# A change to a kernel

A Trainium2 kernel in raw Bass. Each change is traced through the code before it is run; then its result is given, and at the end why.

## The inputs

From the reference program:

~~~python
kernel_name = 'mk_adaln_ffn_d4_seqx_r8_ae2f1e'
~~~

The reference program's inputs, by name, type and shape:

~~~text
x: float32 [128, 32, 512]
cond_128: float32 [128, 128]
fside_S_0: float32 [32]
L0_cond_W0: float32 [128, 128]
L0_cond_b0: float32 [128]
L0_cond_W1: float32 [128, 128]
L0_cond_b1: float32 [128]
L0_cond_W2: float32 [128, 8]
L0_cond_b2: float32 [8]
L0_cond_weight: float32 [8, 32, 32, 1]
L0_cond_bias_k: float32 [8, 32]
L0_ffn_W_base: float32 [512, 512]
L0_ffn_b_base: float32 [512]
L0_ffn_W_gate: float32 [8, 512]
L0_ffn_A: float32 [8, 16, 512]
L0_ffn_B: float32 [8, 512, 16]
L1_cond_weight: float32 [32, 8, 9]
L1_cond_c_weight: float32 [32, 128]
L1_ffn_W_base: float32 [512, 512]
L1_ffn_b_base: float32 [512]
L1_ffn_W_router: float32 [8, 512]
L1_ffn_A_stack: float32 [8, 16, 512]
L1_ffn_B_stack: float32 [8, 512, 16]
L2_cond_W0: float32 [128, 128]
L2_cond_b0: float32 [128]
L2_cond_W1: float32 [128, 128]
L2_cond_b1: float32 [128]
L2_cond_W2: float32 [128, 8]
L2_cond_b2: float32 [8]
L2_cond_weight: float32 [8, 32, 32, 1]
L2_cond_bias_k: float32 [8, 32]
L2_ffn_rmsnorm_weight: float32 [512]
L2_ffn_Wg: float32 [1376, 512]
L2_ffn_Wu: float32 [1376, 512]
L2_ffn_Wd: float32 [512, 1376]
L3_cond_W0: float32 [128, 128]
L3_cond_b0: float32 [128]
L3_cond_W1: float32 [128, 128]
L3_cond_b1: float32 [128]
L3_cond_W2: float32 [128, 8]
L3_cond_b2: float32 [8]
L3_cond_weight: float32 [8, 32, 32, 1]
L3_cond_bias_k: float32 [8, 32]
L3_ffn_base_W: float32 [512, 512]
L3_ffn_base_b: float32 [512]
L3_ffn_router_W: float32 [15, 512]
L3_ffn_router_b: float32 [15]
L3_ffn_A: float32 [8, 16, 512]
L3_ffn_B: float32 [8, 512, 16]
L3_ffn_expert_map: int32 [15]
~~~

## The kernel

This version passes the check below. Parts that the changes do not touch are left out, as marked.

~~~python
import concourse.bass as bass
from concourse import mybir
from contextlib import ExitStack
P = 128
SAMPLES, CH, H = 128, 32, 512
ROWS = SAMPLES * CH
TILES = ROWS // P
SPT = P // CH
KH = H // P
EXPERTS, RANK = 8, 16
ER = EXPERTS * RANK
ROUTED = 15
INNER = 1376
ICH = 344
NCH = INNER // ICH
IK = (INNER + P - 1) // P
ILAST = INNER - (IK - 1) * P
PH = 4
NJ = H // PH
TAPS = 9
OFFSET = 2.0 ** 14
MAGIC = 1.5 * 2.0 ** 23 + OFFSET
QMAX = 127.0
NLOG = {0: EXPERTS, 1: EXPERTS, 3: ROUTED}
PADLOG = {0: 8, 1: 8, 3: 16}
NHL = {l: ER + PADLOG[l] for l in (0, 1, 3)}
NW = {l: H + NHL[l] for l in (0, 1, 3)}
SCALING = {0: 1.0, 1: 2.0, 3: 2.0}
MLPS = (0, 2, 3)
MLPW = 2 * P + EXPERTS + 2
AGG = CH * CH
FIRST_LOOP, LAST_LOOP = 6, 30
STEPS = TILES + 4
GUK = (2 * INNER + P - 1) // P
GU_LAST = 2 * INNER - (GUK - 1) * P
UNITS = GUK + KH
GROUPS = GUK // 2 + KH
QSETS, QPARTS = 4, 3
WSLOTS = 3
FILLS = {0: 6, 1: 6, 2: 5}
FIRST_FILL = {0: 0, 1: 6, 2: 12}
assert GROUPS == 15
PIECES0, PIECES = KH + 1, 3 * (KH + 1) + 1
RT, RT3 = 12, 13
def fill(i, place, quantise, split=None):
    if isinstance(i.at, int) and place <= FILLS.get(i.at, 0):
        n = FIRST_FILL[i.at] + place - 1
        quantise(n)
        if split and n and PIECES0 + n - 1 < PIECES:
            split(PIECES0 + n - 1)
class Tile:
    def __init__(self, base, off, known=None):
        self.base, self.off, self.par, self.known = base, off, off % 2, known or {}
        self.at = base + off if isinstance(base, int) else self.value(1, 0)
    def value(self, mult, add):
        key = (mult, mult * self.off + add)
        if key in self.known:
            return self.known[key]
        return self.base * mult + key[1]
    def back(self, n):
        return Tile(self.base, self.off - n, self.known)
    def live(self):
        return not isinstance(self.at, int) or 0 <= self.at < TILES
def after(eng, sem, tile, per=1, step=None):
    if isinstance(tile.at, int):
        assert tile.at < TILES
        if tile.at < 0:
            return
    eng.wait_ge(sem, tile.value(per, per if step is None else step))
def landed(eng, sems, tile):
    if isinstance(tile.at, int) and tile.at < 0:
        return
    eng.wait_ge(sems[tile.par], tile.value(8, 16 - 8 * tile.par))
def after_last(eng, *uses):
    for sem, tile in uses:
        if tile.live():
            return after(eng, sem, tile)
def at(ap, tile, n=1):
    return ap[bass.ds(tile.value(n, 0), n)]
def build(nc, d):
    fp32, bf16, fp32r = mybir.dt.float32, mybir.dt.bfloat16, mybir.dt.float32r
    i16, i32, u32 = mybir.dt.int16, mybir.dt.int32, mybir.dt.uint32
    ALU, ACT, AX = mybir.AluOpType, mybir.ActivationFunctionType, mybir.AxisListType
    ctx = ExitStack()
    with ctx:
        def sb(name, shape, dt=fp32):
            return ctx.enter_context(nc.sbuf_tensor(name, shape, dt))
        def sem(name):
            return ctx.enter_context(nc.semaphore(name))
        agg_dram = {l: nc.dram_tensor(f"agg{l}", (TILES, P, CH), fp32, kind="Internal").ap() for l in MLPS}
        aggb_dram = {l: nc.dram_tensor(f"aggb{l}", (TILES, P), fp32, kind="Internal").ap() for l in MLPS}
        scales_dram = nc.dram_tensor("scales", (1, (GUK + KH) * P), fp32, kind="Internal").ap()
        w_both = {l: sb(f"w{l}_both", [P, 2, KH, NW[l]], fp32r) for l in (0, 1, 3)}
        w_hi, w_lo = ({l: w_both[l][:, part] for l in (0, 1, 3)} for part in range(2))
        b_hi = {l: sb(f"b{l}_hi", [P, H], fp32r) for l in (0, 1, 3)}
        b_lo = {l: sb(f"b{l}_lo", [P, H], fp32r) for l in (0, 1, 3)}
        conv_hi, conv_lo = sb("conv_hi", [P, 3, P], fp32r), sb("conv_lo", [P, 3, P], fp32r)
        wgu = sb("wgu", [P, KH, 2 * INNER], bf16)
        wd = sb("wd", [P, IK, H], bf16)
        wgu_s = sb("wgu_s", [P, 2 * INNER])
        wd_s = sb("wd_s", [P, H])
        bias = {l: sb(f"bias{l}", [P, H]) for l in (0, 1, 3)}
        rmsw = sb("rmsw", [P, H])
        conv_bias = sb("conv_bias", [P, SAMPLES])
        cond_bias = sb("cond_bias", [P, 3, TILES])
        ident, ident_b = sb("ident", [P, P]), sb("ident_b", [P, P], bf16)
        blocks = sb("blocks", [P, SPT, CH])
        iota_i, iota = sb("iota_i", [P, EXPERTS], i32), sb("iota", [P, EXPERTS])
        router_b = sb("router_b", [P, ROUTED])
        map_i, map_f = sb("map_i", [P, ROUTED], i32), sb("map_f", [P, ROUTED])
        member = sb("member", [P, EXPERTS, ROUTED])
        neg_half, warmed = sb("neg_half", [P, 1]), sb("warmed", [P, 1])
        x0, x1, x2 = ([sb(f"x{n}_{b}", [P, H]) for b in range(2)] for n in range(3))
        xs_hi = {l: sb(f"xs{l}_hi", [P, H], fp32r) for l in MLPS}
        xs_lo = {l: sb(f"xs{l}_lo", [P, H], fp32r) for l in MLPS}
        aw = {l: [sb(f"aw{l}_{b}", [P, CH]) for b in range(2)] for l in MLPS}
        bd = sb("bd", [P, SPT, CH])
        bd_hi = {l: sb(f"bd{l}_hi", [P, P], fp32r) for l in MLPS}
        bd_lo = {l: sb(f"bd{l}_lo", [P, P], fp32r) for l in MLPS}
        cset_hi = [sb(f"c_hi_{b}", [P, KH, P], fp32r) for b in range(2)]
        cset_lo = [sb(f"c_lo_{b}", [P, KH, P], fp32r) for b in range(2)]
        c_hi = {0: cset_hi[0], 1: cset_hi[0], 3: cset_hi[1]}
        c_lo = {0: cset_lo[0], 1: cset_lo[0], 3: cset_lo[1]}
        c0_full = sb("c0_full", [P, H])
        xt = sb("xt", [P, SPT, PH, CH])
        xp_hi = sb("xp_hi", [P, SPT, NJ + 2], fp32r)
        xp_lo = sb("xp_lo", [P, SPT, NJ + 2], fp32r)
        cz = c0_full
        cw = sb("cw", [P, H])
        q_t = sb("q_t", [P, KH, P], bf16)
        q2_t = sb("q2_t", [P, IK, P], bf16)
        small, hidden, hw = sb("small", [P, max(NHL.values())]), sb("hidden", [P, ER]), sb("hw", [P, ER])
        hwt_hi = {l: sb(f"hwt{l}_hi", [P, P], fp32r) for l in (0, 1, 3)}
        hwt_lo = {l: sb(f"hwt{l}_lo", [P, P], fp32r) for l in (0, 1, 3)}
        lg = {l: sb(f"lg{l}", [P, PADLOG[l]]) for l in (0, 1, 3)}
        ls = {l: sb(f"ls{l}", [P, PADLOG[l]]) for l in (0, 1, 3)}
        ex = {l: sb(f"ex{l}", [P, PADLOG[l]]) for l in (0, 1, 3)}
        top = {l: sb(f"top{l}", [P, 8]) for l in (0, 1, 3)}
        top_i = {l: sb(f"top_i{l}", [P, 8], u32) for l in (0, 1)}
        top_f = {l: sb(f"top_f{l}", [P, 8]) for l in (0, 1)}
        kept = {l: sb(f"kept{l}", [P, PADLOG[l]]) for l in (0, 1, 3)}
        kept2 = {l: sb(f"kept2{l}", [P, PADLOG[l]]) for l in (0, 1, 3)}
        picked = sb("picked", [P, EXPERTS, ROUTED])
        rsum = {l: sb(f"rsum{l}", [P, 1]) for l in (0, 1, 3)}
        rinv = {l: sb(f"rinv{l}", [P, 1]) for l in (0, 1, 3)}
        route = {l: sb(f"route{l}", [P, EXPERTS]) for l in (0, 1, 3)}
        ss, ms, rms, am, sinv, scl = (sb(n, [P, 1]) for n in ("ss", "ms", "rms", "am", "sinv", "scl"))
        s1 = [sb(f"s1_{b}", [P, 1]) for b in range(2)]
        s2 = [sb(f"s2_{b}", [P, 1]) for b in range(2)]
        bias_col = {l: [sb(f"bias_col{l}_{b}", [P, 1]) for b in range(2)] for l in MLPS}
        s1q = [sb(f"s1q_{b}", [P, 1]) for b in range(2)]
        am4, am2, s2r, s2inv = sb("am4", [P, NCH]), sb("am2", [P, 1]), sb("s2r", [P, 1]), sb("s2inv", [P, 1])
        gu = sb("gu", [P, 2, 2, ICH])
        gu_flat = gu[:, :, :, :].rearrange("p b a n -> p (b a n)")
        wslot = [gu_flat[:, b * 2 * ICH:(b + 1) * 2 * ICH] for b in range(2)]
        wslot = [gu_flat[:, b * 2 * ICH:(b + 1) * 2 * ICH] for b in range(2)]
        wslot.append(q2_t[:, :, :].rearrange("p k n -> p (k n)").bitcast(fp32))
        late = sb("late", [P, INNER + 3 * H])
        hh = late[:, 0:INNER]
        x3 = [late[:, INNER + b * H:INNER + (b + 1) * H] for b in range(2)]
        c3_full = late[:, INNER + 2 * H:INNER + 3 * H]
        qslots = [late[:, b * H:(b + 1) * H] for b in range(5)]
        qslots += [wgu_s[:, b * H:(b + 1) * H] for b in range(5)] + [wd_s[:, :], cw[:, :]]
        mixed = [[late[:, (2 * m + h) * H:(2 * m + h + 1) * H] for h in range(2)] for m in range(2)]
        mixed.append([late[:, 4 * H:5 * H], x2[0][:, :]])
        c_full = {0: c0_full[:, :], 3: c3_full}
        early = wgu[:, :, :].rearrange("p k n -> p (k n)").bitcast(fp32)
        taken = [0]
        def part(width, parts=P):
            taken[0] += width
            return early[0:parts, taken[0] - width:taken[0]]
        mlp = part(3 * MLPW).rearrange("p (m n) -> p m n", m=3)
        cond_t, ctx_w, ctx_b = part(P), part(P), sb("ctx_b", [P, 1])
        mix = [part(H, EXPERTS) for _ in range(6)]
        att_t = part(3 * P, EXPERTS).rearrange("p (m n) -> p m n", m=3)
        bias_rows = part(3 * P, TILES).rearrange("p (m n) -> p m n", m=3)
        assert taken[0] <= KH * INNER
        netb = sb("netb", [P, P])
        mixb = netb[0:EXPERTS, 0:3 * CH].rearrange("p (m n) -> p m n", m=3)
        b2row = netb[:, 3 * CH:3 * (CH + EXPERTS)].rearrange("p (m n) -> p m n", m=3)
        h1, h2 = x0[1][:, 0:3 * P], xt[:, :, :, :].rearrange("p a b c -> p (a b c)")[:, 0:3 * P]
        att, attx, atte = sb("att", [P, 3, EXPERTS]), sb("attx", [P, 3, EXPERTS]), sb("atte", [P, 3, EXPERTS])
        attm, atts, attr = sb("attm", [P, 3]), sb("atts", [P, 3]), sb("attr", [P, 3])
        aggb_sb = sb("aggb_sb", [P, 3, CH])
        wam, winv, wscale = (sb(n, [P, UNITS]) for n in ("wam", "winv", "wscale"))
        down_am = sb("down_am", [P, KH, QPARTS])
        wscale_t = netb[0:UNITS, :]
        bank = {n: ctx.enter_context(nc.psum_tensor(n, [P, H], fp32))
                for n in ("X1", "X2", "X3", "G", "U", "HB", "YA", "YB")}
        ybank = {0: bank["YA"], 1: bank["YB"], 3: bank["YA"]}
        hb = bank["HB"]
        HT = H - P
        in_mlp, in_cond, in_ctx, in_mix, in_rows, in_map = (
            sem(n) for n in ("in_mlp", "in_cond", "in_ctx", "in_mix", "in_rows", "in_map"))
        in_c2 = [sem(n) for n in ("in_c2_first", "in_c2_others")]
        in_w = [sem(f"in_w{b}") for b in range(WSLOTS)]
        in_q = [sem(f"in_q{b}") for b in range(QSETS)]
        in_scales = sem("in_scales")
        agg_out = [sem(f"agg_out{l}") for l in MLPS]
        scales_out, scales_mm, scales_ok = sem("scales_out"), sem("scales_mm"), sem("scales_ok")
        in_x0 = [sem(f"in_x0_{b}") for b in range(2)]
        in_aw = {l: [sem(f"in_aw{l}_{b}") for b in range(2)] for l in MLPS}
        out_stored = [sem(f"out_stored{b}") for b in range(2)]
        pool_const, ident_ok, blocks_ok, iota_ok, member_ok, pads_ok = (
            sem(n) for n in ("pool_const", "ident_ok", "blocks_ok", "iota_ok", "member_ok", "pads_ok"))
        net_mm, net_act, att_dve, mix_mm, ctx_mm, ctx_ok, c2_mm, c2_ok = (
            sem(n) for n in ("net_mm", "net_act", "att_dve", "mix_mm", "ctx_mm", "ctx_ok", "c2_mm", "c2_ok"))
        mix_ev = [sem(f"mix_ev{l}") for l in MLPS]
        w_hi_ok, w_lo_ok = sem("w_hi_ok"), sem("w_lo_ok")
        q_am, q_all, q_s, q_max, q_mm, q_ev = (sem(n) for n in ("q_am", "q_all", "q_s", "q_max", "q_mm", "q_ev"))
        q_scaled = [sem(n) for n in ("q_scaled_act", "q_scaled_dve")]
        hi_ok, lo_ok, bd_full, bd_hi_ok, bd_lo_ok, cond_mm = (
            {l: sem(f"{n}{l}") for l in MLPS} for n in ("xs_hi", "xs_lo", "bd_full", "bd_hi", "bd_lo", "cond_mm"))
        cf_ok, ct_mm = ({l: sem(f"{n}{l}") for l in (0, 3)} for n in ("cf_ok", "ct_mm"))
        col_ok = {l: sem(f"col_ok{l}") for l in MLPS}
        c_hi_ok, c_lo_ok, hl_mm, y_done, rt, exp_ok, hw_ok, hwt_mm, hwt_hi_ok, hwt_lo_ok, y_mm, xb_ok, x_ok = (
            {l: sem(f"{n}{l}") for l in (0, 1, 3)} for n in (
                "c_hi", "c_lo", "hl_mm", "y_done", "rt", "exp_ok", "hw_ok", "hwt_mm", "hwt_hi", "hwt_lo", "y_mm",
                "xb_ok", "x_ok"))
        t1_mm, xt_ok, t1b_mm, xp_hi_ok, xp_lo_ok, cv_mm, cz_ok, t1c_mm = (
            sem(n) for n in ("t1_mm", "xt_ok", "t1b_mm", "xp_hi", "xp_lo", "cv_mm", "cz_ok", "t1c_mm"))
        cw_ok, sq_ok, st, rms_ok, tq_mm, qt_ok = (sem(n) for n in ("cw_ok", "sq_ok", "st", "rms_ok", "tq_mm", "qt_ok"))
        am_done, rq, warm = (sem(n) for n in ("am_done", "rq", "warm"))
        g_mm, u_mm, g_ok, silu_ok, u_ok, h_ok, am_ok = (
            sem(n) for n in ("g_mm", "u_mm", "g_ok", "silu", "u_ok", "h_ok", "am_ok"))
        st2, r2_ok, tq2_mm, q2t_ok, dn_mm, x3s_ok, x3_ok = (
            sem(n) for n in ("st2", "r2_ok", "tq2_mm", "q2t_ok", "dn_mm", "x3s_ok", "x3_ok"))
        pieces = []
        for l in (0, 1, 3):
            if l == 1:
                pieces.append((d["conv_w"].rearrange("p a n -> p (a n)"),
                               conv_hi[:, :, :].rearrange("p a n -> p (a n)"),
                               conv_lo[:, :, :].rearrange("p a n -> p (a n)"), 3 * P))
            for k in range(KH):
                pieces.append((d[f"w{l}"][:, k, :], w_hi[l][:, k, :], w_lo[l][:, k, :], NW[l]))
# ... lines 236 to 238 left out
        def parts_of(g):
            slots = qslots[g % QSETS * QPARTS:]
            if g < GUK // 2:
                out = []
                for a in range(2):
                    u = 2 * g + a
                    rows = P if u < GUK - 1 else GU_LAST
                    out.append((slots[a], rows, H, d["wgu"][u * P:u * P + rows, :], u))
                return out
            j = g - GUK // 2
            return [(slots[a], P, min(H, INNER - a * H), d["wd"][j * P:(j + 1) * P, a * H:min((a + 1) * H, INNER)],
                     GUK + j) for a in range(QPARTS)]
        def part_target(g, a):
            _, rows, cols, _, u = parts_of(g)[a]
            if g < GUK // 2:
                return wgu[:, :, u * P:u * P + rows]
            return wd[:, a * KH:a * KH + cols // P, (u - GUK) * P:(u - GUK + 1) * P]
        def scaled_by_act(g):
            return 1 if g < GUK // 2 else 2
# ... lines 258 to 262 left out
        QBANKS = ("G", "U", "X3")
        MIXBANKS = (("G", "U"), ("X1", "X2"), ("HB", "X3"))
        def integers(x):
            return x.bitcast(bf16).rearrange("p (n half) -> p n half", half=2)[:, :, 0]
        def mm3(out, lh, ll, rh, rl, start, stop, **kw):
            nc.tensor.matmul(out, lh, rh, start=start, stop=False, **kw)
            nc.tensor.matmul(out, lh, rl, start=False, stop=False, **kw)
            return nc.tensor.matmul(out, ll, rh, start=False, stop=stop, **kw)
        block = ctx.enter_context(nc.Block())
        @block.sync
        def _(sp):
# ... lines 274 to 282 left out
            def piece(n):
                src, _, _, w = pieces[n]
                if n >= WSLOTS:
                    sp.wait_ge(w_hi_ok, n - WSLOTS + 1)
                    sp.wait_ge(w_lo_ok, n - WSLOTS + 1)
                sp.dma_start(wslot[n % WSLOTS][:, 0:w], src).then_inc(in_w[n % WSLOTS], 16)
            sp.dma_start(map_i[:, :], d["expert_map"].broadcast_to((P, ROUTED))).then_inc(in_map, 16)
            for n in range(WSLOTS):
# ... lines 291 to 298 left out
            def mixed_out(m, l):
                sp.wait_ge(mix_ev[m], 3)
                for h in range(2):
                    sp.dma_start(agg_dram[l].rearrange("t (s i) o -> (t s) (i o)", s=SPT)[:, h * H:(h + 1) * H],
                                 mixed[m][h]).then_inc(agg_out[m], 16)
                sp.dma_start(aggb_dram[l].rearrange("t (s o) -> (t s) o", s=SPT),
                             aggb_sb[:, m, :]).then_inc(agg_out[m], 16)
            def bias_back(m, l):
                sp.wait_ge(agg_out[m], 48)
                sp.dma_start(bias_rows[:, m, :], aggb_dram[l]).then_inc(in_c2[min(m, 1)], 16)
            def params(l, t):
                if not t.live():
                    return
                k = MLPS.index(l)
                sp.wait_ge(agg_out[k], 48)
                after(sp, bd_full[l], t.back(2))
                sp.dma_start(aw[l][t.par][:, :], at(agg_dram[l], t).rearrange("t p o -> (t p) o")).then_inc(
                    in_aw[l][t.par], 16)
            def load_next(t):
                if t.live() and not (isinstance(t.at, int) and t.at == 0):
                    after(sp, x_ok[0], t.back(2))
                    sp.dma_start(x0[t.par][:, :], at(d["x"], t, P)).then_inc(in_x0[t.par], 16)
                params(0, t)
                params(2, t.back(2))
                params(3, t.back(4))
            def store(t):
                if not t.live():
                    return
                after(sp, x_ok[3], t)
                sp.dma_start(at(d["out"], t, P), x3[t.par]).then_inc(out_stored[t.par], 16)
            def step(base, off, known=None):
                i = Tile(base, off, known)
                load_next(i.back(-1))
                store(i.back(4))
            def group(g):
                if g < QSETS:
                    for m in range(3):
                        sp.wait_ge(agg_out[m], 48)
                else:
                    sp.wait_ge(q_mm, parts_before[g - QSETS + 1])
                for slot, rows, cols, src, _ in parts_of(g):
                    sp.dma_start(slot[0:rows, 0:cols], src).then_inc(in_q[g % QSETS], 16)
# ... lines 341 to 377 left out
        def _(pool):
# ... lines 379 to 381 left out
            g.memset(neg_half[:, :], -0.5).then_inc(iota_ok, 1)
            g.iota(iota_i[:, :], [[1, EXPERTS]], base=0, channel_multiplier=0).then_inc(iota_ok, 1)
            pool.wait_ge(pool_const, 2)
            g.affine_select(out=ident[:, :], in_=ident[:, :], compare_op=ALU.not_equal, fill=1.0, base=0,
                            pattern=[[-1, P]], channel_multiplier=1).then_inc(ident_ok, 1)
            g.affine_select(out=blocks[:, :, :], in_=blocks[:, :, :], compare_op=ALU.is_ge, fill=0.0, base=0,
                            pattern=[[-CH, SPT], [0, CH]], channel_multiplier=1).then_inc(pool_const, 1)
            pool.wait_ge(pool_const, 3)
            g.affine_select(out=blocks[:, :, :], in_=blocks[:, :, :], compare_op=ALU.is_ge, fill=0.0, base=CH - 1,
                            pattern=[[CH, SPT], [0, CH]], channel_multiplier=-1).then_inc(blocks_ok, 1)
            pool.wait_ge(blocks_ok, 1)
# ... lines 393 to 408 left out
            def built_before(l, t):
                i = t.back(-{0: 0, 2: 2, 3: 4}[l])
                this = [(2, i.back(2)), (3, i.back(4)), (0, i)]
                before = [(2, i.back(3)), (3, i.back(5)), (0, i.back(1))]
                return {0: [], 3: this[2:], 2: this[1:]}[l] + before
            def low(l, t, src, hi, lo):
                if not t.live():
                    return
                after(pool, hi[1], t)
                g.tensor_tensor(lo[0], src, hi[0].bitcast(fp32), ALU.subtract).then_inc(lo[1], 1)
            def x0_low(t):
                if not t.live():
                    return
                landed(pool, in_x0, t)
                low(0, t, x0[t.par][:, :], (xs_hi[0][:, :], hi_ok[0]), (xs_lo[0][:, :], lo_ok[0]))
            def gated(c, t):
                if not t.live():
                    return
                after(pool, silu_ok, t, NCH, c + 1)
                after(pool, u_ok, t, NCH, c + 1)
                if c == 0:
                    after(pool, tq2_mm, t.back(1), 3)
                g.tensor_tensor(hh[:, c * ICH:(c + 1) * ICH], gu[:, c % 2, 1, :], gu[:, c % 2, 0, :],
                                ALU.mult).then_inc(h_ok, 1)
            def add_bias(l, t, x, readers):
                if not t.live():
                    return
                for s in readers:
                    after(pool, s, t)
                g.tensor_tensor(x, x, bias[l][:, :], ALU.add).then_inc(xb_ok[l], 1)
            def step(base, off):
                i = Tile(base, off)
                t1, t2, t3, t4 = (i.back(n) for n in (1, 2, 3, 4))
                gated(3, t3)
# ... lines 443 to 473 left out
        def _(act):
            s = nc.scalar
            def split_hi(n):
                _, hi, _, w = pieces[n]
                act.wait_ge(in_w[n % WSLOTS], 16 * (n // WSLOTS + 1))
                s.activation(hi, wslot[n % WSLOTS][:, 0:w], ACT.Copy).then_inc(w_hi_ok, 1)
            act.wait_ge(iota_ok, 2)
            act.wait_ge(in_mlp, 32)
# ... lines 482 to 502 left out
            def x0_high(t):
                if not t.live():
                    return
                landed(act, in_x0, t)
                after(act, cond_mm[0], t.back(1))
                s.activation(xs_hi[0][:, :], x0[t.par][:, :], ACT.Copy).then_inc(hi_ok[0], 1)
            def cond_out(l, t):
                if not t.live():
                    return
                after(act, cond_mm[l], t)
                after(act, col_ok[l], t)
                s.activation(c_full[l], bank["X2" if l == 0 else "X3"][:, :], ACT.Identity,
                             bias=bias_col[l][t.par][:, :]).then_inc(cf_ok[l], 1)
            def c_high(l, t):
                if not t.live():
                    return
                after(act, ct_mm[l], t)
                if l == 0:
                    after_last(act, (y_done[1], t.back(2)), (y_done[0], t.back(1)))
                else:
                    after(act, y_done[3], t.back(1))
                s.activation(c_hi[l][:, :, :].rearrange("p a b -> p (a b)"), bank["X2" if l == 0 else "X3"][:, :],
                             ACT.Copy).then_inc(c_hi_ok[l], 1)
            def exps(l, t):
                if not t.live():
                    return
                n = NLOG[l]
                if l == 3:
                    after(act, rt[3], t, RT3, 6)
                    s.activation(ex[3][:, 0:n], ls[3][:, 0:n], ACT.Exp, accum_out=rsum[3][:, :]).then_inc(exp_ok[3], 1)
                else:
                    after(act, rt[l], t, RT, 5)
                    s.activation(ex[l][:, 0:n], ls[l][:, 0:n], ACT.Exp).then_inc(exp_ok[l], 1)
            def hwt_high(l, t):
                if not t.live():
                    return
                after(act, hwt_mm[l], t)
                after(act, y_mm[l], t.back(1))
                s.activation(hwt_hi[l][:, :], hb[:, HT:HT + P], ACT.Copy).then_inc(hwt_hi_ok[l], 1)
            def silu(c, t):
                if not t.live():
                    return
                after(act, g_ok, t, NCH, c + 1)
                v = gu[:, c % 2, 0, :]
                s.activation(v, v, ACT.Silu, scale=s1[t.par][:, :]).then_inc(silu_ok, 1)
            def step(base, off):
                i = Tile(base, off)
                t1, t2, t3, t4 = (i.back(n) for n in (1, 2, 3, 4))
                cond_out(0, i)
                silu(3, t3)
                fill(i, 1, quantise, split_hi)
                hwt_high(1, t2)
                c_high(0, i)
                fill(i, 2, quantise, split_hi)
                cond_out(3, t4)
                if i.live():
# ... lines 559 to 565 left out
                if t2.live():
                    after(act, x_ok[1], t2)
                    after(act, cond_mm[2], t2.back(1))
                    s.activation(xs_hi[2][:, :], x2[t2.par][:, :], ACT.Copy).then_inc(hi_ok[2], 1)
                exps(0, i)
                fill(i, 3, quantise, split_hi)
                if t1.live():
                    after(act, t1_mm, t1)
# ... lines 574 to 576 left out
                def product_out(k):
                    after(act, tq2_mm, t3, 3, k + 1)
                    after(act, dn_mm, t3.back(1))
                    src = bank["GUG"[k]][:, :].bitcast(i16)
                    n = 4 if k < 2 else 2
                    out = q2_t[:, 4 * k:4 * k + n, :].rearrange("p a b -> p (a b)")
                    s.activation(out, src[:, 0:n * P], ACT.Identity, bias=-OFFSET).then_inc(q2t_ok, 1)
# ... lines 584 to 596 left out
                hwt_high(0, i)
                fill(i, 4, quantise, split_hi)
                if t2.live():
                    after(act, cw_ok, t2)
# ... lines 601 to 603 left out
                x0_high(i.back(-1))
                fill(i, 5, quantise, split_hi)
                exps(3, t4)
                if t2.live():
# ... lines 608 to 623 left out
                hwt_high(3, t4)
                fill(i, 6, quantise, split_hi)
                silu(1, t2)
                exps(1, t1)
                fill(i, 7, quantise, split_hi)
                silu(2, t2)
            def evacuate(g):
                for a, (_, rows, cols, _, u) in enumerate(parts_of(g)):
# ... lines 632 to 640 left out
                    ins.then_inc(q_ev, 1)
            def quantise(n):
                g = n - 1
                if 0 <= g < GROUPS:
                    act.wait_ge(q_max, g + 1)
                    for slot, rows, cols, _, u in parts_of(g)[0:scaled_by_act(g)]:
                        s.activation(slot[:, 0:cols], slot[:, 0:cols], ACT.Identity, scale=winv[:, u:u + 1],
                                     bias=MAGIC).then_inc(q_scaled[0], 1)
                if n >= 2:
                    evacuate(n - 2)
# ... lines 651 to 661 left out
        def _(dve):
            v = nc.vector
            def split_lo(n):
                _, hi, lo, w = pieces[n]
                dve.wait_ge(w_hi_ok, n + 1)
                v.tensor_tensor(lo, wslot[n % WSLOTS][:, 0:w], hi.bitcast(fp32), ALU.subtract).then_inc(w_lo_ok, 1)
            v.memset(wam[:, :], 1.0).then_inc(q_am, 1)
            for x in (xp_hi, xp_lo):
# ... lines 670 to 697 left out
            for n in range(2):
                split_lo(n)
            for m in range(3):
                dve.wait_ge(mix_mm, 3 * m + 2)
# ... lines 702 to 704 left out
            for m in range(3):
                dve.wait_ge(c2_mm, m + 1)
                v.tensor_copy(cond_bias[:, m, :], bank["X3"][:, P + m * TILES:P + (m + 1) * TILES]).then_inc(c2_ok, 1)
                if m == 0:
                    dve.wait_ge(c2_ok, 1)
                    v.tensor_copy(bias_col[0][0][:, :], cond_bias[:, 0, 0:1]).then_inc(col_ok[0], 1)
                    for n in range(2, piece_end[0]):
                        split_lo(n)
            def bias_column(l, t):
                if not t.live():
                    return
                after(dve, sq_ok if l == 2 else cf_ok[l], t.back(2))
                v.tensor_copy(bias_col[l][t.par][:, :],
                              cond_bias[:, MLPS.index(l), bass.ds(t.at, 1)]).then_inc(col_ok[l], 1)
            def c_low(l, t):
                if not t.live():
                    return
                after(dve, c_hi_ok[l], t)
                v.tensor_tensor(c_lo[l][:, :, :].rearrange("p a b -> p (a b)"), bank["X2" if l == 0 else "X3"][:, :],
                                c_hi[l][:, :, :].rearrange("p a b -> p (a b)").bitcast(fp32),
                                ALU.subtract).then_inc(c_lo_ok[l], 1)
            def small_half(l):
                n = NHL[l]
                v.tensor_copy(small[:, 0:n], hb[:, n:2 * n]).then_inc(rt[l], 1)
            def hidden_sum(l):
                v.tensor_tensor(hidden[:, :], hb[:, 0:ER], small[:, 0:ER], ALU.add).then_inc(rt[l], 1)
            def route_hidden(l, t):
                v.tensor_tensor(hw[:, :].rearrange("p (e r) -> p e r", e=EXPERTS),
                                hidden[:, :].rearrange("p (e r) -> p e r", e=EXPERTS),
                                route[l][:, :, None].broadcast_to((P, EXPERTS, RANK)), ALU.mult).then_inc(hw_ok[l], 1)
            def router01_pick(l, t):
                if not t.live():
                    return
                n = EXPERTS
                after(dve, hl_mm[l], t)
                small_half(l)
                after(dve, rt[l], t, RT, 1)
                v.tensor_tensor(lg[l][:, :], hb[:, ER:ER + n], small[:, ER:ER + n], ALU.add).then_inc(rt[l], 1)
                after(dve, rt[l], t, RT, 2)
                hidden_sum(l)
                v.max(top[l][:, :], lg[l][:, :]).then_inc(rt[l], 1)
                after(dve, rt[l], t, RT, 4)
                v.tensor_scalar(ls[l][:, :], lg[l][:, :], top[l][:, 0:1], None, ALU.subtract).then_inc(rt[l], 1)
                v.max_index(top_i[l][:, :], top[l][:, :], lg[l][:, :]).then_inc(rt[l], 1)
            def router01_weigh(l, t):
                if not t.live():
                    return
                after(dve, rt[l], t, RT, 6)
                v.tensor_copy(top_f[l][:, :], top_i[l][:, :]).then_inc(rt[l], 1)
                after(dve, rt[l], t, RT, 7)
                v.tensor_scalar(kept[l][:, :], iota[:, :], top_f[l][:, 0:1], None, ALU.is_equal).then_inc(rt[l], 1)
                after(dve, rt[l], t, RT, 8)
                v.scalar_tensor_tensor(kept2[l][:, :], iota[:, :], top_f[l][:, 1:2], kept[l][:, :],
                                       ALU.is_equal, ALU.add).then_inc(rt[l], 1)
                after(dve, rt[l], t, RT, 9)
                after(dve, exp_ok[l], t)
                v.scalar_tensor_tensor(kept[l][:, :], ex[l][:, :], 1.0, kept2[l][:, :], ALU.mult, ALU.mult,
                                       accum_out=rsum[l][:, :]).then_inc(rt[l], 1)
                after(dve, rt[l], t, RT, 10)
                v.reciprocal(rinv[l][:, :], rsum[l][:, :]).then_inc(rt[l], 1)
                after(dve, rt[l], t, RT, 11)
                v.tensor_scalar(route[l][:, :], kept[l][:, :], rinv[l][:, :], SCALING[l], ALU.mult,
                                ALU.mult).then_inc(rt[l], 1)
                after(dve, rt[l], t, RT, 12)
                route_hidden(l, t)
# ... lines 770 to 779 left out
                hidden_sum(l)
                v.max(top[l][:, :], lg[l][:, 0:n]).then_inc(rt[l], 1)
                after(dve, rt[l], t, RT3, 5)
                v.tensor_scalar(ls[l][:, 0:n], lg[l][:, 0:n], top[l][:, 0:1], None, ALU.subtract).then_inc(rt[l], 1)
                v.match_replace(kept[l][:, 0:n], top[l][:, :], lg[l][:, 0:n], -3.0e38).then_inc(rt[l], 1)
                after(dve, rt[l], t, RT3, 7)
                v.tensor_tensor(kept2[l][:, 0:n], kept[l][:, 0:n], lg[l][:, 0:n], ALU.is_lt).then_inc(rt[l], 1)
            def router3_weigh(t):
                if not t.live():
                    return
                l, n = 3, ROUTED
                after(dve, rt[l], t, RT3, 8)
                after(dve, exp_ok[l], t)
                v.tensor_tensor(kept[l][:, 0:n], kept2[l][:, 0:n], ex[l][:, 0:n], ALU.mult).then_inc(rt[l], 1)
                v.reciprocal(rinv[l][:, :], rsum[l][:, :]).then_inc(rt[l], 1)
                after(dve, rt[l], t, RT3, 9)
                v.tensor_tensor(picked[:, :, :], kept[l][:, None, 0:n].broadcast_to((P, EXPERTS, n)),
                                member[:, :, :], ALU.mult).then_inc(rt[l], 1)
                after(dve, rt[l], t, RT3, 11)
                v.tensor_reduce(top[l][:, :], picked[:, :, :], axis=AX.X, op=ALU.add).then_inc(rt[l], 1)
                after(dve, rt[l], t, RT3, 12)
                v.tensor_scalar(route[l][:, :], top[l][:, :], rinv[l][:, :], SCALING[l], ALU.mult,
                                ALU.mult).then_inc(rt[l], 1)
                after(dve, rt[l], t, RT3, 13)
                route_hidden(l, t)
            def hwt_low(l, t):
                if not t.live():
                    return
                after(dve, hwt_hi_ok[l], t)
                v.tensor_tensor(hwt_lo[l][:, :], hb[:, HT:HT + P], hwt_hi[l][:, :].bitcast(fp32),
                                ALU.subtract).then_inc(hwt_lo_ok[l], 1)
            def residual(l, t, x_in, x_out, free):
                if not t.live():
                    return
                after(dve, y_mm[l], t)
                after(dve, xb_ok[l], t)
                for sm, b in free:
                    after(dve, sm, b)
                v.tensor_tensor(x_out, ybank[l][:, :], x_in, ALU.add).then_inc(x_ok[l], 1)
            def gate_up(c, t):
                if not t.live():
                    return
                if c >= 2:
                    after(dve, h_ok, t, NCH, c - 1)
                else:
                    after(dve, h_ok, t.back(1), NCH, c + 3)
                after(dve, g_mm, t, NCH, c + 1)
                v.tensor_tensor(gu[:, c % 2, 0, :], bank["G"][:, 0:ICH], wgu_s[:, c * ICH:(c + 1) * ICH],
                                ALU.mult).then_inc(g_ok, 1)
                after(dve, u_mm, t, NCH, c + 1)
                v.tensor_tensor(gu[:, c % 2, 1, :], bank["U"][:, 0:ICH],
                                wgu_s[:, INNER + c * ICH:INNER + (c + 1) * ICH], ALU.mult).then_inc(u_ok, 1)
            def largest(c, t):
                if not t.live():
                    return
                after(dve, h_ok, t, NCH, c + 1)
                v.tensor_reduce(am4[:, c:c + 1], hh[:, c * ICH:(c + 1) * ICH], axis=AX.X, op=ALU.max,
                                apply_absolute_value=True).then_inc(am_ok, 1)
            def step(base, off):
                i = Tile(base, off)
                t1, t2, t3, t4 = (i.back(n) for n in (1, 2, 3, 4))
                hwt_low(1, t2)
                largest(3, t3)
                c_low(0, i)
                if t3.live():
                    after(dve, am_ok, t3, NCH)
                    v.tensor_reduce(am2[:, :], am4[:, :], axis=AX.X, op=ALU.max).then_inc(st2, 1)
                    after(dve, st2, t3, 4, 1)
                    v.tensor_scalar(s2[t3.par][:, :], am2[:, :], s1q[t3.par][:, :], 1e-8, ALU.mult,
                                    ALU.max).then_inc(st2, 1)
                    after(dve, st2, t3, 4, 2)
                    v.reciprocal(s2r[:, :], s2[t3.par][:, :]).then_inc(st2, 1)
                    after(dve, st2, t3, 4, 3)
                    after(dve, r2_ok, t3.back(1), 3)
                    v.tensor_tensor(s2inv[:, :], s2r[:, :], s1[t3.par][:, :], ALU.mult).then_inc(st2, 1)
                fill(i, 1, quantise, split_lo)
                fill(i, 2, quantise, split_lo)
                residual(1, t2, x1[t2.par][:, :], x2[t2.par][:, :], [(x3_ok, t2.back(2))])
                bias_column(2, t2)
                router01_pick(0, i)
                router01_weigh(0, i)
                fill(i, 3, quantise, split_lo)
                if t2.live():
                    after(dve, hi_ok[2], t2)
                    after(dve, cond_mm[2], t2.back(1))
                    v.tensor_tensor(xs_lo[2][:, :], x2[t2.par][:, :], xs_hi[2][:, :].bitcast(fp32),
                                    ALU.subtract).then_inc(lo_ok[2], 1)
                c_low(3, t4)
                hwt_low(0, i)
                fill(i, 4, quantise, split_lo)
                if t2.live():
                    after(dve, cond_mm[2], t2)
                    after(dve, col_ok[2], t2)
                    after(dve, tq_mm, t2.back(1))
                    v.scalar_tensor_tensor(cw[:, :], bank["X1"][:, :], bias_col[2][t2.par][:, :], rmsw[:, :],
                                           ALU.add, ALU.mult).then_inc(cw_ok, 1)
                    after(dve, cw_ok, t2)
                    v.tensor_reduce(am[:, :], cw[:, :], axis=AX.X, op=ALU.max,
                                    apply_absolute_value=True).then_inc(am_done, 1)
                    after(dve, sq_ok, t2)
                    after(dve, rms_ok, t2.back(1))
                    v.tensor_scalar(ms[:, :], ss[:, :], 1.0 / H, 1e-6, ALU.mult, ALU.add).then_inc(st, 1)
                if t1.live():
                    after(dve, xp_hi_ok, t1)
                    v.tensor_tensor(xp_lo[:, :, 1:1 + NJ], bank["X2"][:, :].rearrange("p (s j) -> p s j", s=SPT),
                                    xp_hi[:, :, 1:1 + NJ].bitcast(fp32), ALU.subtract).then_inc(xp_lo_ok, 1)
                if t2.live():
                    after(dve, rms_ok, t2)
                    after(dve, am_done, t2)
                    v.tensor_scalar(am[:, :], am[:, :], rms[:, :], 1.0 / QMAX, ALU.mult, ALU.mult).then_inc(st, 1)
                    after(dve, st, t2, 6, 2)
                    v.tensor_scalar(s1[t2.par][:, :], am[:, :], 1e-8, None, ALU.max).then_inc(st, 1)
                    after(dve, st, t2, 6, 3)
                    v.reciprocal(sinv[:, :], s1[t2.par][:, :]).then_inc(st, 1)
                    after(dve, st, t2, 6, 4)
                    v.tensor_tensor(scl[:, :], sinv[:, :], rms[:, :], ALU.mult).then_inc(st, 1)
                    v.tensor_scalar(s1q[t2.par][:, :], s1[t2.par][:, :], 1.0 / QMAX, None, ALU.mult).then_inc(st, 1)
                    after(dve, st, t2, 6, 6)
                    v.tensor_scalar(cw[:, :], cw[:, :], scl[:, :], MAGIC, ALU.mult, ALU.add).then_inc(rq, 1)
                if t3.live():
                    after(dve, dn_mm, t3)
                    landed(dve, out_stored, t3.back(2))
                    v.scalar_tensor_tensor(x3[t3.par], bank["X3"][:, :], s2[t3.par][:, :], wd_s[:, :], ALU.mult,
                                           ALU.mult).then_inc(x3s_ok, 1)
                residual(0, i, x0[i.par][:, :], x1[i.par][:, :], [(x_ok[1], i.back(2))])
                fill(i, 5, quantise, split_lo)
                router3_pick(t4)
                if t1.live():
                    after(dve, cv_mm, t1)
                    after(dve, t1c_mm, t1.back(1))
                    v.tensor_tensor(cz[:, :].rearrange("p (s j) -> p s j", s=SPT),
                                    bank["X2"][:, :].rearrange("p (s j) -> p s j", s=SPT),
                                    conv_bias[:, bass.ds(t1.at * SPT, SPT)][:, :, None].broadcast_to((P, SPT, NJ)),
                                    ALU.add).then_inc(cz_ok, 1)
                router3_weigh(t4)
                bias_column(0, i.back(-1))
                bias_column(3, t4.back(-1))
                if isinstance(t2.at, int) and t2.at == 0:
                    dve.wait_ge(in_scales, 32)
                gate_up(0, t2)
                hwt_low(3, t4)
                if t1.live():
                    after(dve, c_hi_ok[1], t1)
                    v.tensor_tensor(c_lo[1][:, :, :].rearrange("p r (s c) -> p s r c", s=SPT),
                                    bank["X1"][:, :].rearrange("p (s r c) -> p s r c", s=SPT, r=PH),
                                    c_hi[1][:, :, :].rearrange("p r (s c) -> p s r c", s=SPT).bitcast(fp32),
                                    ALU.subtract).then_inc(c_lo_ok[1], 1)
                fill(i, 6, quantise, split_lo)
                gate_up(1, t2)
                largest(0, t2)
                router01_pick(1, t1)
                fill(i, 7, quantise, split_lo)
                gate_up(2, t2)
                largest(1, t2)
                router01_weigh(1, t1)
                gate_up(3, t2)
                largest(2, t2)
                residual(3, t4, x3[t4.par], x3[t4.par], [])
            def quantise(g):
                if g == GROUPS:
                    dve.wait_ge(scales_mm, 1)
                    v.tensor_copy(wscale_t[:, :], bank["X1"][0:UNITS, 0:P]).then_inc(scales_ok, 1)
                if g >= GROUPS:
                    return
                parts = parts_of(g)
                down = g >= GUK // 2
                dve.wait_ge(in_q[g % QSETS], loads[g])
                dve.wait_ge(q_am, 1)
# ... lines 948 to 975 left out
        def _(pe):
# ... lines 977 to 1007 left out
            def turn_bias(m):
                pe.wait_ge(in_c2[min(m, 1)], 32 if m else 16)
                if m:
                    pe.wait_ge(c2_ok, m)
                else:
                    pe.wait_ge(mix_ev[2], 3)
                tr(bank["X3"][:, P + m * TILES:P + (m + 1) * TILES], bias_rows[:, m, :],
                   ident[0:TILES, 0:TILES]).then_inc(c2_mm, 1)
            turn_bias(0)
            def weights_split(t, first, which):
                if isinstance(t.at, int) and t.at == first:
                    pe.wait_ge(w_hi_ok, piece_end[which])
                    pe.wait_ge(w_lo_ok, piece_end[which])
            def cond(l, t, b, free):
                if not t.live():
                    return
                for s in (hi_ok[l], lo_ok[l], bd_hi_ok[l], bd_lo_ok[l]):
                    after(pe, s, t)
                after_last(pe, *free)
                mm3(bank[b][:, :], bd_hi[l][:, :], bd_lo[l][:, :], xs_hi[l][:, :], xs_lo[l][:, :], True,
                    True).then_inc(cond_mm[l], 1)
            def turn_cond(l, t, b):
                if not t.live():
                    return
                after(pe, cf_ok[l], t)
                for k in range(KH):
                    last = tr(bank[b][:, k * P:(k + 1) * P], c_full[l][:, k * P:(k + 1) * P], ident[:, :])
                last.then_inc(ct_mm[l], 1)
            def hidden_logits(l, t, free):
# ... lines 1037 to 1045 left out
                for k in range(KH):
                    last = mm(hb[:, n:2 * n], c_lo[l][:, k, :], w_hi[l][:, k, H:], start=False,
                              stop=(k == KH - 1))
                last.then_inc(hl_mm[l], 1)
            def base(l, t, free, ks=range(KH)):
                if not t.live():
                    return
                if ks[0] == 0:
                    after_last(pe, *free)
                for k in ks:
                    last = mm3(ybank[l][:, :], c_hi[l][:, k, :], c_lo[l][:, k, :], w_hi[l][:, k, 0:H],
                               w_lo[l][:, k, 0:H], k == 0, False)
                if ks[-1] == KH - 1:
                    last.then_inc(y_done[l], 1)
            def hidden_t(l, t):
                if not t.live():
                    return
                after(pe, hw_ok[l], t)
                tr(hb[:, HT:HT + P], hw[:, :], ident[:, :]).then_inc(hwt_mm[l], 1)
            def lora(l, t):
                if not t.live():
                    return
                after(pe, hwt_hi_ok[l], t)
                after(pe, hwt_lo_ok[l], t)
                mm3(ybank[l][:, :], hwt_hi[l][:, :], hwt_lo[l][:, :], b_hi[l][:, :], b_lo[l][:, :], False,
                    True).then_inc(y_mm[l], 1)
            def turn_product(t, k):
                if not t.live():
                    return
                after(pe, r2_ok, t, 3, k + 1)
                dst = bank["GUG"[k]][:, :].bitcast(bf16)
                if k == 2:
                    after(pe, q2t_ok, t, 4, 1)
                for c in range(4 * k, min(4 * k + 4, IK)):
                    w = P if c < IK - 1 else ILAST
                    last = tr(dst[0:w, (c % 4) * P:(c % 4 + 1) * P], integers(hh[:, c * P:c * P + w]),
                              ident_b[:, :])
                last.then_inc(tq2_mm, 1)
            def gate_up(c, t):
                if not t.live():
                    return
                after(pe, qt_ok, t)
                for w, b, ok, done in ((0, "G", g_ok, g_mm), (1, "U", u_ok, u_mm)):
                    if c:
                        after(pe, ok, t, NCH, c)
                    else:
                        after(pe, q2t_ok, t.back(1), 4)
                    for k in range(KH):
                        at = w * INNER + c * ICH
                        last = mm(bank[b][:, 0:ICH], q_t[:, k, :], wgu[:, k, at:at + ICH], start=(k == 0),
                                  stop=(k == KH - 1))
                    last.then_inc(done, 1)
            def step(base_, off):
                i = Tile(base_, off)
                t1, t2, t3, t4 = (i.back(n) for n in (1, 2, 3, 4))
                front, rear = range(0, KH // 2), range(KH // 2, KH)
                cond(0, i, "X2", [(cz_ok, t2), (c_lo_ok[0], i.back(1))])
                if isinstance(i.at, int) and i.at == 0:
                    turn_bias(1)
                    turn_bias(2)
                    pe.wait_ge(c2_ok, 3)
                fill(i, 1, quantise)
                base(1, t2, [], rear)
                hidden_t(1, t2)
                turn_cond(0, i, "X2")
                fill(i, 2, quantise)
                cond(3, t4, "X3", [(x3s_ok, t4)])
                weights_split(t2, 0, 1)
                lora(1, t2)
                weights_split(i, 0, 0)
                hidden_logits(0, i, [(hwt_lo_ok[1], t2), (hwt_lo_ok[0], i.back(1))])
                fill(i, 3, quantise)
                if t1.live():
                    after(pe, x_ok[0], t1)
                    after_last(pe, (c_lo_ok[0], i), (cz_ok, t2))
                    rows = x1[t1.par][:, :].rearrange("p (j q) -> p q j", q=PH)
                    for q in range(PH):
                        last = tr(bank["X2"][:, q * P:(q + 1) * P], rows[:, q, :], ident[:, :])
                    last.then_inc(t1_mm, 1)
                turn_cond(3, t4, "X3")
                base(0, i, [(x_ok[3], i.back(5)), (x_ok[0], i.back(1))], front)
                turn_product(t3, 0)
                turn_product(t3, 1)
                base(0, i, [], rear)
                turn_product(t3, 2)
                if t1.live():
                    after(pe, xt_ok, t1)
                    for s in range(SPT):
                        last = tr(bank["X2"][:, s * NJ:(s + 1) * NJ],
                                  xt[:, s, :, :].rearrange("p q c -> p (q c)"), ident[:, :])
                    last.then_inc(t1b_mm, 1)
                hidden_t(0, i)
                fill(i, 4, quantise)
                cond(2, t2, "X1", [(c_lo_ok[1], t2)])
                if t3.live():
                    after_last(pe, (c_lo_ok[3], t4), (x3s_ok, t3.back(1)))
                    for c in range(IK):
                        if c in (0, 4, 8):
                            after(pe, q2t_ok, t3, 4, {0: 1, 4: 2, 8: 4}[c])
                        w = P if c < IK - 1 else ILAST
                        last = mm(bank["X3"][:, :], q2_t[0:w, c, :], wd[0:w, c, :], start=(c == 0),
                                  stop=(c == IK - 1))
                    last.then_inc(dn_mm, 1)
                lora(0, i)
                fill(i, 5, quantise)
                weights_split(t4, 0, 3)
                hidden_logits(3, t4, [(hwt_lo_ok[0], i), (hwt_lo_ok[1], t2), (hwt_lo_ok[3], t4.back(1))])
                if t1.live():
                    after(pe, xp_hi_ok, t1)
                    after(pe, xp_lo_ok, t1)
                    weights_split(t1, 0, "conv")
                    out = bank["X2"][:, :].rearrange("p (s j) -> p s j", s=SPT)
                    for n in range(3):
                        last = mm3(out, conv_hi[:, n, :], conv_lo[:, n, :], xp_hi[:, :, n:n + NJ],
                                   xp_lo[:, :, n:n + NJ], n == 0, n == 2)
                    last.then_inc(cv_mm, 1)
                if t2.live():
                    after(pe, rq, t2)
                    for k in range(KH):
                        last = tr(bank["X1"][:, :].bitcast(bf16)[:, k * P:(k + 1) * P],
                                  integers(cw[:, k * P:(k + 1) * P]), ident_b[:, :])
                    last.then_inc(tq_mm, 1)
                base(3, t4, [(x_ok[0], i), (x_ok[3], t4.back(1))], range(KH - 1))
                if isinstance(t2.at, int) and t2.at == 0:
                    pe.wait_ge(q_ev, parts_before[GROUPS])
                gate_up(0, t2)
                if t1.live():
                    after(pe, cz_ok, t1)
                    after_last(pe, (qt_ok, t2), (c_lo_ok[1], t2))
                    for s in range(SPT):
                        last = tr(bank["X1"][:, s * P:(s + 1) * P], cz[:, s * NJ:(s + 1) * NJ], ident[:, :])
                    last.then_inc(t1c_mm, 1)
                fill(i, 6, quantise)
                hidden_t(3, t4)
                base(3, t4, [], rear[1:])
                gate_up(1, t2)
                lora(3, t4)
                weights_split(t1, 0, "w1")
                hidden_logits(1, t1, [(hwt_lo_ok[3], t4), (hwt_lo_ok[0], i), (hwt_lo_ok[1], t2)])
                fill(i, 7, quantise)
                gate_up(2, t2)
                base(1, t1, [(x_ok[1], t2)], front)
                gate_up(3, t2)
            def quantise(g):
                if g == GROUPS:
                    pe.wait_ge(q_max, GROUPS)
                    pe.wait_ge(c_lo_ok[1], 1)
                    tr(bank["X1"][0:UNITS, 0:P], wscale[:, :], ident[:, :]).then_inc(scales_mm, 1)
                g -= 2
                if g < 0:
                    return
                for a, (slot, rows, cols, _, _) in enumerate(parts_of(g)):
                    by_act = a < scaled_by_act(g)
                    if by_act:
                        pe.wait_ge(q_scaled[0], act_before[g] + a + 1)
                    else:
                        pe.wait_ge(q_scaled[1], g + 1)
                    n = parts_before[g] + a
                    if n >= 3:
                        pe.wait_ge(q_ev, n - 2)
                    for k in range(0, cols, P):
                        w = min(P, cols - k)
                        last = tr(bank[QBANKS[n % 3]][:, :].bitcast(bf16)[0:w, k:k + rows],
                                  integers(slot[0:rows, k:k + w]), ident_b[0:rows, 0:rows])
                    last.then_inc(q_mm, 1)
                if g == GROUPS - 2:
                    pe.wait_ge(scales_ok, 1)
            pe.wait_ge(ctx_ok, 1)
            pe.wait_ge(pads_ok, 5)
            for i in range(0, FIRST_LOOP):
                step(i - i % 2, i % 2)
            with pe.Fori(FIRST_LOOP, LAST_LOOP, 2) as i:
                step(i, 0)
                step(i, 1)
            for i in range(LAST_LOOP, STEPS):
                step(i - i % 2, i % 2)
def kernel(**inputs):
# ... lines 1223 to 1228 left out
    def chunks(m):
        return m.reshape(KH, P, -1).transpose(1, 0, 2)
# ... lines 1231 to 1250 left out
    arrays = {
# ... lines 1252 to 1256 left out
        "ctx_w": np.tile(a["L1_cond_c_weight"].T, (1, PH)),
        "ctx_b": np.tile(a["fside_S_0"], PH)[:, None],
# ... lines 1259 to 1276 left out
    for name, v in arrays.items():
        v = c(v)
        sent[f"in_{name}"] = v
        dram[name] = nc.dram_tensor(f"in_{name}", v.shape, mb.dt.from_np(v.dtype), kind="ExternalInput").ap()
    dram["out"] = nc.dram_tensor("out_0", (ROWS, H), mb.dt.float32, kind="ExternalOutput").ap()
# ... lines 1282 to 1285 left out
~~~

## The check

Each version is built for the chip and then run in the instruction-level simulator with its race detector on. The run must end, and the outputs must be finite and agree with the reference within bounds. A version can fail by a data race, a semaphore race, a deadlock, NaN or inf, wrong values, a read of memory that it has not written, or a refusal by the build. The simulator fills memory that was never written with NaN and refuses most reads of bytes that still belong to an earlier tile.

## Change 1, to the kernel above

~~~diff
--- before.py
+++ after.py
@@ -857,13 +857,13 @@
                 residual(1, t2, x1[t2.par][:, :], x2[t2.par][:, :], [(x3_ok, t2.back(2))])
                 bias_column(2, t2)
                 router01_pick(0, i)
-                router01_weigh(0, i)
-                fill(i, 3, quantise, split_lo)
                 if t2.live():
                     after(dve, hi_ok[2], t2)
                     after(dve, cond_mm[2], t2.back(1))
                     v.tensor_tensor(xs_lo[2][:, :], x2[t2.par][:, :], xs_hi[2][:, :].bitcast(fp32),
                                     ALU.subtract).then_inc(lo_ok[2], 1)
+                router01_weigh(0, i)
+                fill(i, 3, quantise, split_lo)
                 c_low(3, t4)
                 hwt_low(0, i)
                 fill(i, 4, quantise, split_lo)
@@ -1123,20 +1123,21 @@
                         last = tr(bank["X2"][:, q * P:(q + 1) * P], rows[:, q, :], ident[:, :])
                     last.then_inc(t1_mm, 1)
                 turn_cond(3, t4, "X3")
-                base(0, i, [(x_ok[3], i.back(5)), (x_ok[0], i.back(1))], front)
+                base(0, i, [(x_ok[3], i.back(5)), (x_ok[0], i.back(1))], front[:1])
                 turn_product(t3, 0)
+                base(0, i, [], front[1:])
                 turn_product(t3, 1)
                 base(0, i, [], rear)
-                turn_product(t3, 2)
                 if t1.live():
                     after(pe, xt_ok, t1)
                     for s in range(SPT):
                         last = tr(bank["X2"][:, s * NJ:(s + 1) * NJ],
                                   xt[:, s, :, :].rearrange("p q c -> p (q c)"), ident[:, :])
                     last.then_inc(t1b_mm, 1)
-                hidden_t(0, i)
+                turn_product(t3, 2)
                 fill(i, 4, quantise)
                 cond(2, t2, "X1", [(c_lo_ok[1], t2)])
+                hidden_t(0, i)
                 if t3.live():
                     after_last(pe, (c_lo_ok[3], t4), (x3s_ok, t3.back(1)))
                     for c in range(IK):
~~~

### Trace

1. The diff, hunk by hunk.
 - DVE `step`: the `xs_lo[2]` subtract (waits `hi_ok[2]`, `cond_mm[2]`; increments `lo_ok[2]`) moves ahead of `router01_weigh(0, i)` and `fill(i, 3, ...)`.
 - PE `step`: `base(0, i, ..., front)` on bank YA becomes `front[:1]` and `front[1:]`, with `turn_product(t3, 0)` (bank G) between them.
 - PE `step`: `turn_product(t3, 2)` (bank G, `tq2_mm`) moves behind the `t1b_mm` transposes into X2.
 - PE `step`: `hidden_t(0, i)` (HB, `hwt_mm[0]`) moves behind `fill(i, 4, quantise)` and `cond(2, t2, "X1", ...)`.

2. DVE move: can the earlier `hi_ok[2]` wait block? ACT issues `xs_hi[2]` before `exps(0, i)`, and `router01_weigh` already waits on `exp_ok[0]`. At i=2, t2=0, `xs_hi[2]` needs `x_ok[1]` of tile 0, incremented by `residual(1, t2, ...)` earlier on DVE. ACT therefore needs nothing from weigh in order to reach `hi_ok[2]`. The overwrite of `xs_lo[2]` keeps `after(dve, cond_mm[2], t2.back(1))`. This closes.

3. Split base: KH=4, `front = range(0, 2)`. The slices are range(0,1) and range(1,2), then rear range(2,4). The free waits go with `ks[0] == 0`, so they come before the k=0 matmul. `start` is true only at k=0, and `y_done` is incremented after k=3. The transposes between go to G and U, different banks from YA, so a bit clear there does not reach YA's sum. By the Trainium skill's PSUM page, clearing covers only the bank written. Closed.

4. `turn_product(t3, 2)` later: it still waits `r2_ok` at 3 and `q2t_ok` at 1 per tile. PE now waits `xt_ok` first. The printed ACT code waits `t1_mm` before `product_out` is defined, but the `xt` activation is in omitted lines 574 to 576. `t1_mm` is issued earlier on PE. The order of ACT's product calls is left out (584 to 596), so nothing printed shows a fault here.

5. `hidden_t(0, i)` behind `cond(2, t2)`: cond needs `lo_ok[2]`, now issued on DVE before weigh and before `hwt_low(0, i)`. It also needs the bd semaphores, whose producers are left out. No printed line makes cond depend on `hwt_mm[0]`.

6. `hidden_t(0, i)` behind `fill(i, 4, quantise)`: does any fill at place 4 wait for something that follows hwt on another engine? Numbers: n = FIRST_FILL + place - 1.
 - Step 0, place 4: n=3.
 - Step 1, place 4: n=9.
 - Step 2, place 4: n = 12+3 = 15, and 4 <= FILLS[2]=5, so it runs. `i.at` is the integer 2.

7. For n=3 and n=9, PE takes groups 1 and 7. ACT scales group g in `quantise(g+1)`, place 3 here, which lies before `hwt_high(0, i)`. The DVE scaling line is left out. Evacuation of the earlier group also falls in ACT's place 3. No printed wait closes a cycle at these trips.

8. For n=15, `g == GROUPS` holds on PE. It waits `q_max` at 15 and `c_lo_ok[1]` at 1, transposes `wscale` into X1 and increments `scales_mm`. Then `g -= 2` gives 13, whose parts are transposed. `if g == GROUPS - 2:` is 13 == 13, so PE executes `pe.wait_ge(scales_ok, 1)`.

9. Who increments `scales_ok`? The printed increment is in DVE's `quantise(15)`: `v.tensor_copy(wscale_t...).then_inc(scales_ok, 1)`. DVE calls it at step 2, place 4, directly after `hwt_low(0, i)`. That call first does `after(dve, hwt_hi_ok[0], t)`, value 3 for tile 2.

10. `hwt_hi_ok[0]` reaches 3 only through ACT's `hwt_high(0, i)` in step 2, which waits `after(act, hwt_mm[0], t)`, value 3. PE's `hidden_t` supplies that third increment. It was issued before `fill(i, 4)`; now it stands after the fill and after `cond(2)`.

11. Could an earlier increment stand in? `hwt_mm[0]` has one increment per tile: tiles 0 and 1 give 2, and 3 is needed. So PE at `scales_ok >= 1` waits for DVE, DVE at `hwt_hi_ok[0] >= 3` waits for ACT, ACT at `hwt_mm[0] >= 3` waits for PE. Each engine's instruction stream is in order at a wait, so the cycle does not open.

12. Weighing: the hi/lo move and the split base show no fault. The cycle at step 2, place 4, holds on every schedule, since all three waits are unconditional there. It arises before any output is stored, as the first store belongs to step 4. The forecast is a hang in tile step 2.

Verdict before the run: it deadlocks (chance of passing: 2 in 100).

### Result

The version deadlocked.

~~~text
DeadlockException: Deadlock detected!
simulate(): machine quiescent with 8 timeline(s) still parked — deadlock:
  Core 0: DVE waits for ACT, ACT waits for PE, PE waits for DVE.
  The program has branches, so an instruction said to be still to come may never run.
  Core 0: DVE is stuck at I-2352 (TensorTensor, kernel.py:809): hwt_hi0 (Sem208) is 2 and must be >= 3. ACT I-1211 (Activation, kernel.py:541) would add 1, but comes 1 instruction after I-1210, where ACT is stuck; 7 more instructions would add to it.
  Core 0: ACT is stuck at I-1210 (EventSemaphore, just before kernel.py:541): hwt_mm0 (Sem205) is 2 and must be >= 3. PE I-4588 (Matmult, kernel.py:1064) would add 1, but comes 6 instructions after I-4581, where PE is stuck; 7 more instructions would add to it.
  Core 0: PE is stuck at I-4581 (EventSemaphore, just before kernel.py:268): scales_ok (Sem121) is 0 and must be >= 1. DVE I-2354 (TensorCopy, kernel.py:941) would add 1, but comes 1 instruction after I-2352, where DVE is stuck.
  Core 0: SP is stuck at I-208 (DMACopy, kernel.py:361): scales_ok (Sem121) is 0 and must be >= 1. DVE I-2354 (TensorCopy, kernel.py:941) would add 1, but comes 1 instruction after I-2352, where DVE is stuck.
  Core 0: PL is stuck at I-461 (TensorTensor, kernel.py:450): st (Sem233) is 0 and must be >= 1. DVE I-2361 (TensorScalarPtr, kernel.py:881) would add 1, but comes 5 instructions after I-2352, where DVE is stuck; 59 more instructions would add to it.
~~~

## Trying a fix

Step 11 found this cycle: PE needs `scales_ok` (0, wants 1), DVE needs `hwt_hi0` (2, wants 3), ACT needs `hwt_mm0` (2, wants 3). `hidden_t(0, i)` must precede `fill(i, 4, quantise)`; delaying the fill past `cond(2, t2, ...)` would instead overwrite that product in X1.

~~~diff
--- before.py
+++ after.py
@@ -1136,7 +1136,7 @@
                     last.then_inc(t1b_mm, 1)
                 turn_product(t3, 2)
+                hidden_t(0, i)
                 fill(i, 4, quantise)
                 cond(2, t2, "X1", [(c_lo_ok[1], t2)])
-                hidden_t(0, i)
                 if t3.live():
                     after_last(pe, (c_lo_ok[3], t4), (x3s_ok, t3.back(1)))
~~~

PE now issues the third `hwt_mm[0]` increment before it waits for `scales_ok`, so ACT and DVE can reach the copy of `wscale_t`. The `xs_lo[2]` move, the split `base` and the later `turn_product(t3, 2)` stay. No count changes. The remaining risk is a dependence in ACT's left-out lines 574 to 596 that the first hang hid; the printed waits show none, so a pass is likely. Chance of passing: 90 in 100.

The patched version passed the check.

The run confirms that this order removes the ring and that ACT's left-out lines conflict with none of the moves kept; it was not run on a chip. The patch cures the fault and gives up `hidden_t(0, i)` behind `cond(2, t2, ...)`, even at later steps, where no fill at place 4 runs. The forecast's "left-out lines 574 to 596" is wrong: 577 to 583 are printed.

## Why change 1 failed

Each engine's stream stops at its own unmet wait, so an increment that another engine needs before it can answer must be issued ahead of that wait; the rule comes from the code and the message. Before the change `hidden_t(0, i)` stood ahead of the fill. A chip would hang too, since the waits are unconditional at this step; the Trainium skill's page on debugging hangs names unsatisfiable semaphore waits as a cause.

The trace in hindsight. The forecast was right. Steps 8 to 11 decided it, and they hold, counts included. Step 4 left the order of ACT's `product_out` calls open, step 5 the producers of the bd semaphores, and step 7 DVE's scaling line, all in omitted code. The message shows PE, ACT and DVE reaching step 2's ring, so no stall came in steps 0 and 1. The moved `turn_product(t3, 2)` first runs live at step 3, which the hang hid; the patched version keeps that move, the `xs_lo[2]` move and the split `base`, and passes.

To carry over. When a producer is moved behind a call whose waits depend on the step, such as `fill(i, 4, quantise)`, evaluate that call at every step where its waits differ and check whether an engine it waits for needs the moved increment first, directly or through another engine.
